# A change to a kernel

A Trainium2 kernel in raw Bass. Each change is traced through the code before it is run; then its result is given, and at the end why.

## The inputs

The reference program's inputs, by name, type and shape:

~~~text
L0_attn_x: float32 [16, 512, 128]
L0_attn_Wq: float32 [128, 128]
L0_attn_Wk: float32 [128, 128]
L0_attn_Wv: float32 [128, 128]
L0_attn_Wproj: float32 [128, 128]
L0_attn_lambda_q1: float32 [4]
L0_attn_lambda_k1: float32 [4]
L0_attn_lambda_q2: float32 [4]
L0_attn_lambda_k2: float32 [4]
L0_ffn_ln1_w: float32 [128]
L0_ffn_ln2_w: float32 [128]
L0_ffn_Wq: float32 [128, 128]
L0_ffn_Wk: float32 [128, 32]
L0_ffn_Wv: float32 [128, 32]
L0_ffn_Wo: float32 [128, 128]
L0_ffn_Wr: float32 [128, 8]
L0_ffn_Wg: float32 [8, 128, 256]
L0_ffn_Wu: float32 [8, 128, 256]
L0_ffn_Wd: float32 [8, 256, 128]
L1_attn_Wq: float32 [8, 128, 128]
L1_attn_bq: float32 [8, 128]
L1_attn_Wk: float32 [8, 128, 128]
L1_attn_bk: float32 [8, 128]
L1_attn_Wv: float32 [8, 128, 128]
L1_attn_bv: float32 [8, 128]
L1_attn_Wo: float32 [8, 128, 128]
L1_attn_bo: float32 [8, 128]
L1_attn_ln1_s: float32 [8, 128]
L1_attn_ln1_b: float32 [8, 128]
L1_attn_W1: float32 [8, 128, 512]
L1_attn_b1: float32 [8, 512]
L1_attn_W2: float32 [8, 512, 128]
L1_attn_b2: float32 [8, 128]
L1_attn_ln2_s: float32 [8, 128]
L1_attn_ln2_b: float32 [8, 128]
L1_ffn_fast_b: float32 [16, 16]
L1_ffn_w_fc: float32 [512, 128]
L1_ffn_w_proj: float32 [128, 512]
L1_ffn_u: float32 [512, 16]
L1_ffn_v: float32 [16, 128]
L1_ffn_gate: float32 []
~~~

## The kernel

This version passes the check below. Parts that the changes do not touch are left out, as marked.

~~~python
from contextlib import ExitStack
import concourse.bass as bass
from concourse import mybir
F32 = mybir.dt.float32
BF16 = mybir.dt.bfloat16
ALU = mybir.AluOpType
ACT = mybir.ActivationFunctionType
AX = mybir.AxisListType
P = 128
SEQ = 512
NT = SEQ // P
HD = 8
# ... lines 13 to 19 left out
HEAD_COLS = 1280
# ... lines 21 to 32 left out
def grouped_attention(nc, C, XT, H, R, NB):
    VD = 8
    KV = 4
    KR = 6 * HD
    RING = 5
    BUF = 3
    LATER = {0: (512, 384), 2: (896, 128), 1: (1024, 256)}
# ... lines 40 to 44 left out
    with ExitStack() as ctx:
        def sb(name, shape, dt=F32):
            return ctx.enter_context(nc.sbuf_tensor("ga_" + name, shape, dt))
        def sem(name):
            own.append(nc.alloc_semaphore(name="ga_" + name))
            return own[-1]
# ... lines 51 to 63 left out
        rotA = sb("rotA", [P, SEQ])
# ... lines 65 to 72 left out
        PT = sb("PT", [P, RING, 2, HEAD_COLS])
# ... lines 74 to 78 left out
        rsum = sb("rsum", [P, 4 * NT])
# ... lines 80 to 108 left out
        stq = nc.dram_tensor("ga_stq", (2, P, 6, SEQ), BF16, kind="Internal").ap()
        stk = nc.dram_tensor("ga_stk", (2, KV * HD, 6, SEQ), BF16, kind="Internal").ap()
# ... lines 111 to 135 left out
        kk_done = sem("kk_done")
        sum_copied = sem("sum_copied")
        rotated = sem("rotated")
        q_two = sem("q_two")
        k_two = sem("k_two")
        q_split = sem("q_split")
        k_split = sem("k_split")
        q_stored = sem("q_stored")
        k_stored = sem("k_stored")
        m_stored = sem("m_stored")
        q_loaded = sem("q_loaded")
        k_loaded = sem("k_loaded")
        m_loaded = sem("m_loaded")
        max_filled = sem("max_filled")
        max_taken = sem("max_taken")
        shift_ready = sem("shift_ready")
        m_turned = sem("m_turned")
        mT_copied = sem("mT_copied")
        scored = sem("scored")
        probs = sem("probs")
        av_ready = sem("av_ready")
        o_copied = sem("o_copied")
        o_turned = sem("o_turned")
        o_used = sem("o_used")
        y_ready = sem("y_ready")
        yT_filled = sem("yT_filled")
        yT_copied = sem("yT_copied")
        proj_filled = sem("proj_filled")
        sum_done = sem("sum_done")
        clipped = sem("clipped")
        squared = sem("squared")
        row_ready = sem("row_ready")
        h_turned = sem("h_turned")
        h_copied = sem("h_copied")
        logits_filled = sem("logits_filled")
        logits_taken = sem("logits_taken")
        sel_ready = sem("sel_ready")
        ranks_filled = sem("ranks_filled")
        ranks_taken = sem("ranks_taken")
        slots_ready = sem("slots_ready")
# ... lines 176 to 187 left out
        def pe_program(pe):
# ... lines 189 to 291 left out
                return qT[r, buf, pair, :], kT[r, buf, pair // 2, :]
            def mask(banks, turned):
                for half in range(2):
                    for i in range(2):
                        r = slice(64 * i, 64 * i + 64)
                        pe.matmul(banks[:, i, :].rearrange("p (a n) -> p a n", a=NT)[
                                      :, :, 64 * half:64 * half + 64],
                                  C["half_masks"][r, turned, half, :],
                                  C["identb"][r, r].unsqueeze(1).to_broadcast([64, NT, 64]),
                                  start=(half == 0), stop=False, skip_group_check=True)
            def score(n, part):
                u = 3 * n + part
                if n % 8 == 0 and part == 0:
                    pe.wait_ge(m_loaded, 32 * (n // 8 + 1))
                max_before = u + 3 * AHEAD - 2
                if max_before <= LAST_MAX:
                    pe.wait_ge(max_taken, max_before + 1)
                else:
                    pe.wait_ge(probs, u - 2)
                banks = score_banks(u)
                if part == 0:
                    mask(banks, 1)
                for j in ((0, 1, 2, 3), (0, 2), (1,))[part]:
                    for i in range(2):
                        q, k = operands(n, i, KR + 3)
                        bank = banks[:, i, :]
                        if part == 0:
                            o, cols, q0 = j * P, P, j * P
                        else:
                            o, cols = LATER[j]
                            o, q0 = o - 512 * part, SEQ - cols
                        last = pe.matmul(bank[:, o:o + cols], k[:, j * P:(j + 1) * P],
                                         q[:, q0:q0 + cols], start=(part > 0),
                                         stop=(part > 0 or j == 3), skip_group_check=True)
                last.then_inc(scored, 1)
            def max_scores(n, part):
                u = 3 * n + part
                if n % 8 == 0 and part == 0:
                    pe.wait_ge(q_loaded, 32 * (n // 8 + 1))
                    pe.wait_ge(k_loaded, 32 * (n // 8 + 1))
                score_before = u - 3 * AHEAD - 1
                if score_before >= 0:
                    pe.wait_ge(probs, score_before + 1)
                elif u >= 3:
                    pe.wait_ge(max_taken, u - 2)
                banks = max_banks(u)
                if part == 0:
                    mask(banks, 0)
                for a, o in ((0, 0), (1, P), (2, 2 * P), (3, 3 * P)) if part == 0 else (
                        (3, 0), (1, 3 * P)) if part == 1 else ((2, 0),):
                    for i in range(2):
                        q, k = operands(n, i, KR)
                        k0, cols = (a * P, P) if part == 0 else (0, a * P)
                        last = pe.matmul(banks[:, i, o:o + cols], q[:, a * P:(a + 1) * P],
                                         k[:, k0:k0 + cols], start=(part > 0),
                                         stop=(part > 0 or a == 3), skip_group_check=True)
                last.then_inc(max_filled, 1)
            def weigh(n, rounds):
                for r in rounds:
                    j, off = r // 2, r % 2
                    for c in range(4):
                        o, cols = LATER[j] if off else (j * P, P)
                        q0 = SEQ - cols if off else j * P
                        last = pe.matmul(O[32 * c:32 * c + 32, q0:q0 + cols],
                                         V[:, (n // 4) % BUF, j, n % 4, :],
                                         PT[:, (2 * n + c // 2) % RING, c % 2, o:o + cols],
# ... lines 358 to 362 left out
            for b in range(-3, NB + 2):
                p, c, c2, c3, r = b - 1, b + 1, b + 2, b + 3, b - 2
                for s in range(8):
                    n = 8 * b + s + 1
                    m = 8 * b + s + 1 + AHEAD
                    group = 4 * b + s // 2 - 1
                    attending, scanning = 0 <= n < 8 * NB, 0 <= m < 8 * NB and b > -2
                    weighing = 0 <= group < 4 * NB
# ... lines 371 to 376 left out
                    if s == 2 and exists(p):
                        turn_o(p, 3)
                    if s == 3 and exists(r):
                        rank(r)
                    if s == 4 and exists(b):
                        turn_o(b, 0)
                    if s == 5 and exists(c):
                        turn_max(c)
                    if s == 6 and exists(b):
                        turn_o(b, 1)
                    if s == 7 and exists(c3):
                        project_qs(c3)
                    if scanning:
                        max_scores(m, 0)
                    if weighing and s % 2 == 0:
                        pe.wait_ge(probs, 6 * group + 6)
                        if group:
                            pe.wait_ge(o_copied, group)
                        weigh(group, EARLY[0])
                    if weighing and s % 2 == 1:
                        weigh(group, DIAG[0])
                    if attending:
                        score(n, 1)
                    if scanning:
                        max_scores(m, 1)
                    if s == 0 and exists(c2):
                        sum_k(c2)
                    if s == 1 and exists(r):
                        route(r)
                    if s == 2 and exists(c2):
                        project_v(c2)
                    if s == 3 and exists(p):
                        turn_y(p)
                    if s == 4 and exists(p):
                        project_out(p)
                    if s == 5 and exists(c3):
                        turn_x(c3)
                    if s == 6 and exists(c3):
                        project_q(c3)
                    if s == 7 and exists(c3):
# ... lines 417 to 421 left out
                    if weighing and s % 2 == 0:
                        weigh(group, EARLY[1])
                    if weighing and s % 2 == 1:
                        weigh(group, DIAG[1]).then_inc(av_ready, 1)
# ... lines 426 to 429 left out
        def act_program(act):
# ... lines 431 to 454 left out
            def copy_o(b, g):
                n = 4 * b + g
                act.wait_ge(av_ready, n + 1)
                if n:
                    act.wait_ge(o_turned, n)
                act.activation(oT[:, :], O[:, :], ACT.Copy).then_inc(o_copied, 1)
# ... lines 461 to 476 left out
            def exponentials(n, part):
                u = 3 * n + part
                act.wait_ge(scored, u + 1)
                if part == 0 and n >= RING:
                    act.wait_ge(av_ready, (n - RING) // 2 + 1)
                lo, hi = ((0, 512), (512, 1024), (1024, 1280))[part]
                act.activation(PT[:, n % RING, :, lo:hi],
                               score_banks(u)[:, :, 0:hi - lo], ACT.Exp, scale=SCALE
                               ).then_inc(probs, 1)
            act.preload_act_table_set("natural_log_exp_and_others")
            act.wait_ge(zeroed, 1)
            for b in range(-3, NB + 2):
                p, c, c2, c3, r = b - 1, b + 1, b + 2, b + 3, b - 2
                for s in range(8):
                    n = 8 * b + s + 1
                    attending = 0 <= n < 8 * NB
                    if s == 0 and exists(p):
                        copy_o(p, 2)
                    if s == 2 and exists(p):
                        copy_o(p, 3)
                    if s == 4 and exists(b):
                        copy_o(b, 0)
                    if s == 6 and exists(b):
                        copy_o(b, 1)
# ... lines 501 to 522 left out
        def pool_program(pool):
# ... lines 524 to 554 left out
            def rotate(c):
                pool.wait_ge(sin_done, c + 1)
                pool.tensor_tensor(rotA[:, :], rotA[:, :], rotB[:, :], ALU.add).then_inc(rotated, 1)
# ... lines 558 to 569 left out
            def make_rows(p):
# ... lines 571 to 576 left out
                    pool.wait_ge(h_turned, p - 1)
                    pool.wait_ge(scattered[p % 2], 16 * 2 * NT * (p // 2))
                pool.tensor_scalar(rows[:, p % 2, :, P], token[:, :], float(SEQ * p), None, ALU.add)
                pool.tensor_tensor(rows[:, p % 2, :, 0:P], H[:, 4 * p:4 * p + 4, :],
                                   ss[:, :].unsqueeze(2).to_broadcast([P, NT, P]), ALU.mult
                                   ).then_inc(row_ready, 1)
            def scatter(r, j, tiles):
                done = 16 * 2 * NT * (r // 2)
                pool.wait_ge(row_ready, r + 1)
                if j == 0:
                    pool.wait_ge(slots_ready, r + 1)
                elif tiles[0] == 0:
                    pool.wait_ge(scattered[r % 2], done + 16 * NT)
                    pool.tensor_scalar(rows[:, r % 2, :, P], rows[:, r % 2, :, P],
                                       float(NTOK), None, ALU.add)
                    pool.drain()
                for t in tiles:
                    pool.indirect_dma_start(
                        xs[:, :], bass.IndirectOffsetOnAxis(ap=R["slot"][:, r % 2, j, t:t + 1], axis=0),
                        rows[:, r % 2, t, :], None).then_inc(scattered[r % 2], 16)
            scales(0)
            residual(0)
            scales(1)
            for b in range(-3, NB + 2):
                p, c2, c3, r = b - 1, b + 2, b + 3, b - 2
                for s in range(8):
                    if s == 0 and exists(c2):
                        rotate(c2)
                    if s == 1 and exists(c2):
                        third_q(c2)
                        third_k(c2)
                    if s == 3 and 2 <= c3 < NB:
                        scales(c3)
                        normalise(c3)
                    if s == 5 and 1 <= c3 < NB:
                        residual(c3)
                    if s == 5 and exists(p):
                        clip(p)
                    if s == 6 and exists(p):
                        make_rows(p)
                    if s >= 4 and exists(r):
                        scatter(r, s // 6, ((0, 1), (2, 3))[s % 2])
            for half in range(2):
                pool.wait_ge(scattered[half], 16 * 2 * NT * (NB // 2))
        def dve_program(v):
            def measure(c):
                if c:
                    v.wait_ge(h_ready, c)
                for t in range(NT):
                    v.bn_stats(stats[:, t, :], tile_of(XT, c, t))
                v.drain()
                for t in range(NT):
                    last = v.bn_aggr(mv[:, t, :], stats[:, t, :])
                last.then_inc(stats_ready, 1)
# ... lines 631 to 638 left out
            def cosines(c):
                v.wait_ge(q_filled, c + 1)
                v.tensor_tensor(rotA[:, :], M[:, :], rope[:, 0, :], ALU.mult).then_inc(cos_done, 1)
# ... lines 642 to 659 left out
            def split_q(c):
# ... lines 661 to 663 left out
                v.tensor_copy(partsQ[:, 0, :], rotA[:, :])
                v.drain()
                v.tensor_tensor(rotB[:, :], rotA[:, :], partsQ[:, 0, :], ALU.subtract)
# ... lines 667 to 704 left out
            def combine(b, g):
                v.wait_ge(o_turned, 4 * b + g + 1)
                o = M[:, :].rearrange("p (a d) -> p a d", d=32)
                v.reciprocal(rsum[:, :], o[:, :, VD])
# ... lines 709 to 712 left out
                shares = rsum[:, :].rearrange("p (t c) -> p t c", t=NT).unsqueeze(3)
                last = v.tensor_tensor(lanes, o[:, :, 0:VD].rearrange("p (t c) d -> p t c d", t=NT),
                                       shares.to_broadcast([P, NT, 4, VD]), ALU.mult)
# ... lines 716 to 725 left out
            def choose(r):
# ... lines 727 to 740 left out
                v.tensor_tensor(one[:, :, :, :].rearrange("p j t e -> p (j t) e"),
                                C["iota8"][:, :].unsqueeze(1).to_broadcast([P, 2 * NT, E]),
                                topf[:, :, :].rearrange("p j t -> p (j t)").unsqueeze(2
                                ).to_broadcast([P, 2 * NT, E]), ALU.is_equal)
# ... lines 745 to 747 left out
            def place(r):
                v.wait_ge(ranks_filled, r + 1)
                v.tensor_tensor(pos[:, :, :], M[:, 0:NT * E].rearrange("p (t e) -> p t e", t=NT),
                                run[:, :].unsqueeze(1).to_broadcast([P, NT, E]), ALU.add)
# ... lines 752 to 762 left out
            def make_plan():
# ... lines 764 to 769 left out
                v.tensor_tensor(over[:, 0:16, :].rearrange("p k e -> p e k"),
                                n.unsqueeze(2).to_broadcast([P, E, 16]),
                                steps.unsqueeze(1).to_broadcast([P, E, 16]), ALU.is_gt)
# ... lines 773 to 775 left out
                v.tensor_tensor(over[:, 0:E, :], tiles.unsqueeze(1).to_broadcast([P, E, E]),
# ... lines 777 to 780 left out
                v.tensor_tensor(over[:, :, :], below.unsqueeze(1).to_broadcast([P, TILES, E]),
                                tile_no.unsqueeze(2).to_broadcast([P, TILES, E]), ALU.is_le)
# ... lines 783 to 785 left out
                v.tensor_tensor(over[:, :, :], over[:, :, :],
                                tiles.unsqueeze(1).to_broadcast([P, TILES, E]), ALU.mult)
# ... lines 788 to 809 left out
            measure(0)
# ... lines 811 to 825 left out
            for b in range(-3, NB + 2):
                p, c, c2, c3, r = b - 1, b + 1, b + 2, b + 3, b - 2
                for s in range(8):
# ... lines 829 to 854 left out
                    if s == 6 and c3 == 0:
                        measure(1)
# ... lines 857 to 866 left out
                    if s == 2 and 2 <= c3 < NB:
                        measure(c3)
# ... lines 869 to 876 left out
        def sp_program(sp):
            def store_q(c):
# ... lines 879 to 881 left out
                sp.dma_start(stq[c % 2, :, 0:3, :], partsQ[:, 0:1, :].to_broadcast([P, 3, SEQ])
                             ).then_inc(q_stored, 16)
                sp.dma_start(stq[c % 2, :, 3:5, :], partsQ[:, 1:2, :].to_broadcast([P, 2, SEQ])
                             ).then_inc(q_stored, 16)
                sp.dma_start(stq[c % 2, :, 5:6, :], partsQ[:, 2:3, :]).then_inc(q_stored, 16)
            def store_k(c):
# ... lines 888 to 890 left out
                sp.dma_start(stk[c % 2, :, 0:3, :], partsK[:, 0:3, :]).then_inc(k_stored, 16)
                sp.dma_start(stk[c % 2, :, 3:5, :], partsK[:, 0:2, :]).then_inc(k_stored, 16)
                sp.dma_start(stk[c % 2, :, 5:6, :], partsK[:, 0:1, :]).then_inc(k_stored, 16)
            def load_q(c):
# ... lines 895 to 897 left out
                for e in range(2):
                    sp.dma_start(qT[64 * e:64 * e + KR, c % BUF, :, :],
                                 stq[c % 2].rearrange("(p e d) s n -> e (d s) p n", e=2, d=HD)[e]
                                 ).then_inc(q_loaded, 16)
            def load_k(c):
                sp.wait_ge(k_stored, 48 * (c + 1))
                for e in range(2):
                    sp.dma_start(kT[64 * e:64 * e + KR, c % BUF, :, :],
                                 stk[c % 2].rearrange("(g d) s n -> (d s) g n", d=HD)
# ... lines 907 to 931 left out
            for e in range(2):
                sp.dma_start(kT[64 * e + KR:64 * e + KR + 3, :, :, :].rearrange("p c g n -> p (c g) n"),
                             mT[0:3, :].unsqueeze(1).to_broadcast([3, BUF * KV, SEQ])
                             ).then_inc(ones_loaded, 16)
            sp.wait_ge(zeroed, 1)
            for k in range(SPARE):
                sp.dma_start(rows_of(xs, E * REGION + SEQ * k),
                             blank[:, :].unsqueeze(1).to_broadcast([P, NT, ROW])).then_inc(padded, 16)
# ... lines 940 to 950 left out
            for e in range(E):
                row = sp.value_load(R["pads"][0:1, e:e + 1], min_val=0, max_val=E * REGION)
                sp.dma_start(rows_of(xs, row), blank[:, :].unsqueeze(1).to_broadcast([P, NT, ROW])
# ... lines 954 to 963 left out
def diff_attention(nc, C, XT, NB):
    VD = 16
    KR = 6 * HD
    RING = 6
# ... lines 968 to 973 left out
    with ExitStack() as ctx:
        def sb(name, shape, dt=F32):
            return ctx.enter_context(nc.sbuf_tensor("da_" + name, shape, dt))
        def sem(name):
            own.append(nc.alloc_semaphore(name="da_" + name))
            return own[-1]
# ... lines 980 to 984 left out
        lam_s = sb("lam_s", [P, 8])
# ... lines 986 to 992 left out
        rotA = sb("rotA", [P, 2, SEQ])
        rotB = sb("rotB", [P, 2, SEQ])
        parts = sb("parts", [P, 2, 3, SEQ], BF16)
# ... lines 996 to 998 left out
        PT = sb("PT", [P, RING, 2, HEAD_COLS])
        oT = sb("oT", [P, SEQ])
        rsum = sb("rsum", [P, NT, 4])
# ... lines 1002 to 1004 left out
        stq = nc.dram_tensor("da_stq", (2, P, 6, SEQ), BF16, kind="Internal").ap()
        stk = nc.dram_tensor("da_stk", (2, P, 6, SEQ), BF16, kind="Internal").ap()
# ... lines 1007 to 1010 left out
        w_loaded = sem("w_loaded")
        x_loaded = [sem("x_loaded0"), sem("x_loaded1")]
        lam_sums = sem("lam_sums")
        lam_exps = sem("lam_exps")
        lam_ready = sem("lam_ready")
        zeroed = sem("zeroed")
        stats_ready = sem("stats_ready")
        rstd_ready = sem("rstd_ready")
        xn_ready = sem("xn_ready")
        xT_filled = sem("xT_filled")
        xT_copied = sem("xT_copied")
        filled = [sem("q_filled"), sem("k_filled")]
        turned_filled = [sem("qs_filled"), sem("ks_filled")]
        sq_ready = [sem("q_sq_ready"), sem("k_sq_ready")]
        cos_done = [sem("q_cos_done"), sem("k_cos_done")]
        sin_done = [sem("q_sin_done"), sem("k_sin_done")]
        rotated = [sem("q_rotated"), sem("k_rotated")]
        ss_filled = [sem("q_ss_filled"), sem("k_ss_filled")]
        ss_taken = [sem("q_ss_taken"), sem("k_ss_taken")]
        rs_ready = [sem("q_rs_ready"), sem("k_rs_ready")]
        normed = [sem("q_normed"), sem("k_normed")]
        two_ready = [sem("q_two_ready"), sem("k_two_ready")]
        split = [sem("q_split"), sem("k_split")]
        stored = [sem("q_stored"), sem("k_stored")]
        loaded = [[sem("q_loaded0"), sem("q_loaded1")], [sem("k_loaded0"), sem("k_loaded1")]]
        v_filled = sem("v_filled")
        v_taken = sem("v_taken")
        x_ready = sem("x_ready")
        shared_half = sem("shared_half")
        y_scored = sem("y_scored")
        probs_x = sem("probs_x")
        probs_y = sem("probs_y")
        masked = sem("masked")
        av_ready = sem("av_ready")
        o_copied = sem("o_copied")
        o_turned = sem("o_turned")
        o_used = sem("o_used")
        y_ready = sem("y_ready")
        yT_filled = sem("yT_filled")
        yT_copied = sem("yT_copied")
        proj_filled = sem("proj_filled")
        out_done = sem("out_done")
        Q, K = 0, 1
        def pe_program(pe):
# ... lines 1055 to 1180 left out
            def weigh(n, rounds):
                for r in rounds:
                    j, off = r // 2, r % 2
                    for c in range(4):
                        if off:
                            o, cols = later(c % 2)[j]
                        else:
                            o, cols = j * P, P
                        q0 = SEQ - cols if off else j * P
                        last = pe.matmul(O[32 * c:32 * c + 32, q0:q0 + cols],
                                         V[:, (n // 4) % 2, j, 2 * (n % 4) + c % 2, :],
                                         PT[:, (2 * n + c // 2) % RING, c % 2, o:o + cols],
# ... lines 1193 to 1210 left out
            for b in range(NB + 1):
                p, c, c2 = b - 1, b + 1, b + 2
                tail, now, then, next_but_one = b >= 1, b < NB, c < NB, c2 < NB
                for m in range(8):
                    n = 8 * b + m + 1
                    group = 4 * b + m // 2 - 1
                    weighing = 0 <= group < 4 * NB
# ... lines 1218 to 1225 left out
                    if m == 4 and tail:
                        turn_y(p)
                    if m == 5 and tail:
                        project_out(p)
                    if m == 6 and next_but_one:
                        project_q(c2)
                    if m == 7 and next_but_one:
                        project_k(c2)
                    if weighing and m % 2 == 0:
                        pe.wait_ge(probs_y, 2 * group + 2)
                        if group:
                            pe.wait_ge(o_copied, group)
                        weigh(group, EARLY[0])
                    if weighing and m % 2 == 1:
                        pe.wait_ge(masked, 2 * group + 2)
                        weigh(group, DIAG[0])
                    if n < 8 * NB:
                        score_later(n)
                    if m == 0 and tail:
                        turn_o2(p)
                    if m == 2 and tail:
# ... lines 1247 to 1249 left out
                    if m == 4 and now:
                        turn_o0(b)
                    if m == 5 and next_but_one:
                        turn_x(c2)
                    if m == 6 and now:
                        turn_o1(b)
                    if m == 7 and next_but_one:
                        project_qs(c2)
                    if weighing and m % 2 == 0:
                        weigh(group, EARLY[1])
                    if weighing and m % 2 == 1:
                        weigh(group, DIAG[1]).then_inc(av_ready, 1)
        def act_program(act):
# ... lines 1263 to 1291 left out
            def exp_diagonal(n):
                act.wait_ge(x_ready, n + 1)
                if n >= RING:
                    act.wait_ge(av_ready, (n - RING) // 2 + 1)
                act.activation(PT[:, n % RING, :, 0:512], SX[:, :, :], ACT.Exp, scale=SCALE
                               ).then_inc(probs_x, 1)
            def exp_later(n):
                act.wait_ge(y_scored, n + 1)
                act.activation(PT[:, n % RING, :, 512:HEAD_COLS],
# ... lines 1301 to 1305 left out
            act.activation(lam_s[:, 2:4], lam_s[:, 0:2], ACT.Exp).then_inc(lam_exps, 1)
# ... lines 1307 to 1317 left out
            for b in range(NB + 1):
                p, c, c2 = b - 1, b + 1, b + 2
                tail, then, next_but_one = b >= 1, c < NB, c2 < NB
                for m in range(8):
# ... lines 1322 to 1330 left out
                    if m == 6 and next_but_one:
                        square(c2, Q)
                    if m == 7 and next_but_one:
# ... lines 1334 to 1336 left out
                    if m == 4 and tail:
                        copy_yT(p)
                    if m == 5 and next_but_one:
                        copy_xT(c2)
        def pool_program(pool):
            def rsqrt_stats(c):
                pool.wait_ge(stats_ready, c + 1)
                pool.tensor_tensor(rstd[:, :], mv[:, :, 1], C["ln_eps"][:, :], ALU.add)
                pool.drain()
                pool.tensor_tensor(rstd[:, :], rstd[:, :], C["half"][:, 0:NT], ALU.pow
                                   ).then_inc(rstd_ready, 1)
            def rotate(c, x):
                pool.wait_ge(sin_done[x], c + 1)
                pool.tensor_tensor(rotA[:, x, :], rotA[:, x, :], rotB[:, x, :], ALU.add
                                   ).then_inc(rotated[x], 1)
            def third(c, x):
                pool.wait_ge(two_ready[x], c + 1)
                pool.tensor_tensor(parts[:, x, 2, :], rotB[:, x, :], parts[:, x, 1, :], ALU.subtract
                                   ).then_inc(split[x], 1)
            def mask(n):
                pool.wait_ge(probs_x, n + 1)
                d = PT[:, n % RING, :, 0:512].rearrange("p i (j q) -> p i j q", j=NT)
                pool.affine_select(d, d, [[0, 2], [0, NT], [1, P]], ALU.is_ge, 0.0, base=0,
                                   channel_multiplier=-1).then_inc(masked, 1)
            rsqrt_stats(0)
            rotate(0, Q)
            rotate(0, K)
            third(0, Q)
            third(0, K)
            rsqrt_stats(1)
            mask(0)
            for b in range(NB):
                c, c2 = b + 1, b + 2
                for m in range(8):
                    n = 8 * b + m + 1
                    if n < 8 * NB:
                        mask(n)
                    if m == 0 and c < NB:
                        rotate(c, Q)
                        rotate(c, K)
                    if m == 2 and c < NB:
                        third(c, Q)
                    if m == 3 and c < NB:
                        third(c, K)
                    if m == 4 and c2 < NB:
                        rsqrt_stats(c2)
        def dve_program(v):
            def measure(c):
                v.wait_ge(x_loaded[c % 2], 16 * (c // 2 + 1))
                for t in range(NT):
                    v.bn_stats(stats[:, t, :], tile_of(XT, c, t))
                v.drain()
                for t in range(NT):
                    last = v.bn_aggr(mv[:, t, :], stats[:, t, :])
                last.then_inc(stats_ready, 1)
            def centre(c):
                v.wait_ge(rstd_ready, c + 1)
                if c:
                    v.wait_ge(xT_filled, c)
                for t in range(NT):
                    last = v.tensor_scalar(xn[:, t, :], tile_of(XT, c, t), mv[:, t, 0:1],
                                           rstd[:, t:t + 1], ALU.subtract, ALU.mult)
                last.then_inc(xn_ready, 1)
            def cosines(c, x):
                v.wait_ge(filled[x], c + 1)
                v.wait_ge(sq_ready[x], c + 1)
                v.tensor_tensor(rotA[:, x, :], M[:, 0, :], rope[:, 0, :], ALU.mult
                                ).then_inc(cos_done[x], 1)
            def sines(c, x):
                v.wait_ge(turned_filled[x], c + 1)
                if c:
                    v.wait_ge(split[x], c)
                v.tensor_tensor(rotB[:, x, :], M[:, 1 - x, :], rope[:, 1, :], ALU.mult
                                ).then_inc(sin_done[x], 1)
            def split_two(c, x):
                v.wait_ge(rotated[x], c + 1)
                v.wait_ge(rs_ready[x], c + 1)
                v.tensor_tensor(rotA[:, x, :], rotA[:, x, :], rs[:, x, :], ALU.mult
                                ).then_inc(normed[x], 1)
                v.drain()
                if c:
                    v.wait_ge(stored[x], 48 * c)
                v.tensor_copy(parts[:, x, 0, :], rotA[:, x, :])
                v.drain()
                v.tensor_tensor(rotB[:, x, :], rotA[:, x, :], parts[:, x, 0, :], ALU.subtract)
                v.drain()
                v.tensor_copy(parts[:, x, 1, :], rotB[:, x, :]).then_inc(two_ready[x], 1)
            def copy_o(b, g):
                n = 4 * b + g
                v.wait_ge(av_ready, n + 1)
                if n:
                    v.wait_ge(o_turned, n)
                v.tensor_copy(oT[:, :], O[:, :]).then_inc(o_copied, 1)
            def combine(b, g):
                v.wait_ge(o_turned, 4 * b + g + 1)
                o = M[:, 0 if g in (0, 3) else 1, :]
                v.reciprocal(rsum[:, :, :], o.rearrange("p (t c d) -> p t c d", t=NT, c=4)[:, :, :, VD])
                v.drain()
                v.tensor_scalar(rsum[:, :, 2:4], rsum[:, :, 2:4], lam_s[:, 6:7], None, ALU.mult)
                v.drain()
                v.tensor_tensor(u[:, :, :, :].rearrange("p t c d -> p (t c) d"),
                                o.rearrange("p (a d) -> p a d", d=32)[:, :, 0:VD],
                                rsum[:, :, :].rearrange("p t c -> p (t c)").unsqueeze(2).to_broadcast(
                                    [P, 4 * NT, VD]), ALU.mult).then_inc(o_used, 1)
                v.drain()
                if g == 0 and b:
                    v.wait_ge(yT_filled, b)
                last = v.tensor_tensor(
                    y[:, :, 32 * g:32 * g + 32].rearrange("p t (c d) -> p t c d", c=2),
                    u[:, :, 0:2, :], u[:, :, 2:4, :], ALU.add)
                if g == 3:
                    last.then_inc(y_ready, 1)
                else:
                    v.drain()
            def add_out(p):
                v.wait_ge(proj_filled, p + 1)
                x = XT[:, 4 * p:4 * p + 4, :]
                v.tensor_tensor(x, M[:, 1, :].rearrange("p (t d) -> p t d", t=NT), x, ALU.add
                                ).then_inc(out_done, 1)
            v.memset(V[:, :, :, :, :], 0.0)
            v.drain()
            v.memset(V[:, :, :, :, VD:VD + 1], 1.0).then_inc(zeroed, 1)
            measure(0)
            centre(0)
            v.wait_ge(w_loaded, 16 * 8)
            v.tensor_tensor(lam[:, 0, :], lam[:, 0, :], lam[:, 1, :], ALU.mult)
            v.tensor_tensor(lam[:, 2, :], lam[:, 2, :], lam[:, 3, :], ALU.mult)
            v.drain()
            v.tensor_reduce(lam_s[:, 0:2], lam[:, 0:4:2, :], AX.X, ALU.add).then_inc(lam_sums, 1)
            v.wait_ge(lam_exps, 1)
            v.tensor_scalar(lam_s[:, 4:5], lam_s[:, 2:3], -1.0, None, ALU.mult)
            v.drain()
            v.tensor_tensor(lam_s[:, 5:6], lam_s[:, 3:4], lam_s[:, 4:5], ALU.add)
            v.drain()
            v.tensor_scalar(lam_s[:, 6:7], lam_s[:, 5:6], -C["lambda_init"], None, ALU.add)
            cosines(0, Q)
            cosines(0, K)
            sines(0, Q)
            sines(0, K)
            measure(1)
            split_two(0, Q)
            split_two(0, K)
            centre(1)
            cosines(1, Q)
            cosines(1, K)
            for b in range(NB + 1):
                p, c, c2 = b - 1, b + 1, b + 2
                tail, now, then, next_but_one = b >= 1, b < NB, c < NB, c2 < NB
                if then:
                    sines(c, Q)
                    sines(c, K)
                if tail:
                    combine(p, 2)
                    copy_o(p, 3)
                if then:
                    split_two(c, Q)
                if tail:
                    combine(p, 3)
                if then:
                    split_two(c, K)
                if now:
                    copy_o(b, 0)
                if next_but_one:
                    measure(c2)
                if now:
                    combine(b, 0)
                if next_but_one:
                    centre(c2)
                if tail:
                    add_out(p)
                if now:
                    copy_o(b, 1)
                if next_but_one:
                    cosines(c2, Q)
                if now:
                    combine(b, 1)
                if next_but_one:
                    cosines(c2, K)
                if now:
                    copy_o(b, 2)
        def sp_program(sp):
            def load_x(b):
                sp.dma_start(XT[:, 4 * b:4 * b + 4, :], C["x_dram"][b].rearrange("(t p) d -> p t d", p=P)
                             ).then_inc(x_loaded[b % 2], 16)
            def store_q(c):
                sp.wait_ge(split[Q], c + 1)
                if c >= 2:
                    sp.wait_ge(loaded[Q][1], 32 * (c - 1))
                sp.dma_start(stq[c % 2, :, 0:3, :], parts[:, Q, 0:1, :].to_broadcast([P, 3, SEQ])
                             ).then_inc(stored[Q], 16)
                sp.dma_start(stq[c % 2, :, 3:5, :], parts[:, Q, 1:2, :].to_broadcast([P, 2, SEQ])
                             ).then_inc(stored[Q], 16)
                sp.dma_start(stq[c % 2, :, 5:6, :], parts[:, Q, 2:3, :]).then_inc(stored[Q], 16)
            def store_k(c):
                sp.wait_ge(split[K], c + 1)
                if c >= 2:
                    sp.wait_ge(loaded[K][1], 32 * (c - 1))
                sp.dma_start(stk[c % 2, :, 0:3, :], parts[:, K, 0:3, :]).then_inc(stored[K], 16)
                sp.dma_start(stk[c % 2, :, 3:5, :], parts[:, K, 0:2, :]).then_inc(stored[K], 16)
                sp.dma_start(stk[c % 2, :, 5:6, :], parts[:, K, 0:1, :]).then_inc(stored[K], 16)
            def load(c, x, dram, T, half):
                if half == 0:
                    sp.wait_ge(stored[x], 48 * (c + 1))
                    if c >= 2:
                        sp.wait_ge(y_scored, 8 * (c - 1))
                for e in range(2):
                    sp.dma_start(
                        T[64 * e:64 * e + KR, c % 2, 4 * half:4 * half + 4, :],
                        dram[c % 2].rearrange("(p e d) s n -> e (d s) p n", e=2, d=HD)[e][
                            :, 4 * half:4 * half + 4, :]
                    ).then_inc(loaded[x][half], 16)
            load_x(0)
            sp.dma_start(w[:, :, :], C["a_w_dram"]).then_inc(w_loaded, 16)
            sp.dma_start(heads[:, :], C["heads_dram"]).then_inc(w_loaded, 16)
            sp.dma_start(rope[:, :, :], C["a_rope_dram"]).then_inc(w_loaded, 16)
            sp.dma_start(wout[:, :], C["a_wout_dram"]).then_inc(w_loaded, 16)
            for i in range(4):
                sp.dma_start(lam[:, i, :], C["lam_dram"][i].unsqueeze(0).to_broadcast([P, 4])
                             ).then_inc(w_loaded, 16)
            load_x(1)
            for c in range(NB):
                store_q(c)
                store_k(c)
                load(c, Q, stq, qT, 0)
                load(c, K, stk, kT, 0)
                load(c, Q, stq, qT, 1)
                load(c, K, stk, kT, 1)
# ... lines 1564 to 1594 left out
        def sem(name):
            own.append(nc.alloc_semaphore(name="moe_" + name))
            return own[-1]
# ... lines 1598 to 1739 left out
def collect(nc, C, XT, H, XC, R, NB):
    GR = 4
    own = []
    with ExitStack() as ctx:
        def sb(name, shape, dt=F32):
            return ctx.enter_context(nc.sbuf_tensor("tc_" + name, shape, dt))
        def sem(name):
            own.append(nc.alloc_semaphore(name="tc_" + name))
            return own[-1]
# ... lines 1749 to 1801 left out
        def pool_program(pool):
            def scale_first(b):
                pool.wait_ge(loaded[b % GR], 32 * (b // GR + 1))
                pool.tensor_tensor(g[:, b % GR, 0, :, :], g[:, b % GR, 0, :, :],
                                   R["share"][:, 1, NT * b:NT * b + NT].unsqueeze(2
                                   ).to_broadcast([P, NT, P]), ALU.mult).then_inc(first_scaled, 1)
# ... lines 1808 to 1825 left out
        def dve_program(v):
# ... lines 1827 to 1839 left out
            def measure(b):
                if b:
                    v.wait_ge(stats_ready, b)
                for t in range(NT):
                    v.bn_stats(stats[:, t, :], XT[:, NT * b + t, :])
                v.drain()
                if b >= 2:
                    v.wait_ge(rstd_ready, b - 1)
                for t in range(NT):
                    last = v.bn_aggr(mv[:, b % 2, t, :], stats[:, t, :])
                last.then_inc(stats_ready, 1)
            for b in range(NB):
                add_experts(b)
                measure(b)
# ... lines 1854 to 1877 left out
def load_ternary_weights(sp, C, W, w_loaded):
# ... lines 1879 to 1883 left out
    sp.dma_start(W["gate"][:, :], C["gate_dram"].to_broadcast([P, 1])).then_inc(w_loaded, 16)
def ternary_stage(nc, C, XT, XC, W, NB):
# ... lines 1886 to 1889 left out
    with ExitStack() as ctx:
# ... lines 1891 to 1894 left out
        def sem(name):
            return C["sems"].enter_context(nc.semaphore("ff_" + name))
# ... lines 1897 to 1922 left out
        stored = [sem("stored0"), sem("stored1")]
# ... lines 1924 to 1988 left out
        def pool_program(pool):
            def rsqrt_stats(c):
                pool.wait_ge(stats_ready, c + 1)
                pool.tensor_tensor(rstd[:, c % 2, :], mv[:, c % 2, :, 1], C["ln_eps"][:, :],
                                   ALU.add)
                pool.drain()
                pool.tensor_tensor(rstd[:, c % 2, :], rstd[:, c % 2, :], C["half"][:, 0:NT],
                                   ALU.pow).then_inc(rstd_ready, 1)
            rsqrt_stats(0)
            rsqrt_stats(1)
            for b in range(NB):
# ... lines 2000 to 2005 left out
                if b + 2 < NB:
                    rsqrt_stats(b + 2)
        def dve_program(v):
# ... lines 2009 to 2014 left out
            def measure(c):
                for t in range(NT):
                    v.bn_stats(stats[:, c % 2, t, :], XT[:, 4 * c + t, :])
                v.drain()
                for t in range(NT):
                    last = v.bn_aggr(mv[:, c % 2, t, :], stats[:, c % 2, t, :])
                last.then_inc(stats_ready, 1)
# ... lines 2022 to 2030 left out
            def give(b):
                v.wait_ge(y_filled, b + 1)
                if b >= 2:
                    v.wait_ge(stored[b % 2], 16 * (b // 2))
# ... lines 2035 to 2038 left out
            measure(0)
            centre(0)
            add_back(1)
            measure(1)
            centre(1)
            for b in range(NB):
# ... lines 2045 to 2050 left out
                if b + 2 < NB:
                    add_back(b + 2)
                    measure(b + 2)
# ... lines 2054 to 2058 left out
        with nc.Block() as block:
            @block.sync
            def _(sp):
                for b in range(NB):
                    sp.wait_ge(y_ready, b + 1)
                    sp.dma_start(C["out_dram"][b].rearrange("(t p) d -> p t d", p=P),
                                 yo[:, b % 2, :, :]).then_inc(stored[b % 2], 16)
                for par in range(2):
                    sp.wait_ge(stored[par], 16 * (NB // 2))
# ... lines 2068 to 2073 left out
def linear_blocks(nc, C, XC, NBLK, NB):
# ... lines 2075 to 2078 left out
    with ExitStack() as ctx:
# ... lines 2080 to 2083 left out
        def sem(name):
            return C["sems"].enter_context(nc.semaphore("lb_" + name))
# ... lines 2086 to 2115 left out
        Q = ps("Q", [P, 512])
        K = ps("K", [P, 512])
# ... lines 2118 to 2386 left out
        def pool_program(pool):
            def rsqrt_stats(i, ready, mv, out, done):
                pool.wait_ge(ready, i + 1)
                pool.tensor_tensor(out[:, :], mv[:, :, 1], eps[:, 0:1].to_broadcast([P, NT]), ALU.add)
                pool.drain()
                pool.tensor_tensor(out[:, :], out[:, :], C["half"][:, 0:NT], ALU.pow
                                   ).then_inc(done, 1)
            def part(g, old, on):
# ... lines 2395 to 2400 left out
                if on(4):
                    rsqrt_stats(g - 4, stats2_ready, mv2, rstd2, rstd2_ready)
                if on(1):
                    rsqrt_stats(g - 1, stats1_ready, mv1, rstd1, rstd1_ready)
# ... lines 2405 to 2431 left out
        def dve_program(v):
            def measure(M, stats, mv, ready):
                for t in range(NT):
                    v.bn_stats(stats[:, t, :], M[:, t * P:(t + 1) * P])
                v.drain()
                for t in range(NT):
                    last = v.bn_aggr(mv[:, t, :], stats[:, t, :])
                last.then_inc(ready, 1)
# ... lines 2440 to 2444 left out
            def part(g, old, on):
# ... lines 2446 to 2488 left out
                if on(4):
                    v.wait_ge(y2_turned, g - 4 + 1)
                    measure(M2, stats2, mv2, stats2_ready)
                if on(1):
                    v.wait_ge(y1_turned, g - 1 + 1)
                    measure(M1, stats1, mv1, stats1_ready)
# ... lines 2495 to 2506 left out
            def ternary(k):
# ... lines 2508 to 2520 left out
                if k == 1:
                    v.tensor_tensor(ti, w, rcp[:, 0:KC].unsqueeze(2).to_broadcast([P, KC, P]),
# ... lines 2523 to 2530 left out
                if k == 2:
# ... lines 2532 to 2536 left out
                    v.tensor_tensor(w, ti, scl[:, 0:KC].unsqueeze(2).to_broadcast([P, KC, P]),
# ... lines 2538 to 2573 left out
def layer_stack_kernel(nc, C):
    NB, NBLK = C["x_dram"].shape[0], C["bqkv_dram"].shape[0]
    NTILES = NB * NT
    with ExitStack() as sems, ExitStack() as ctx:
# ... lines 2578 to 2587 left out
        R = {"slot": sb("slot", [P, 2, 2, NT], mybir.dt.uint32),
# ... lines 2589 to 2591 left out
             "xs": nc.dram_tensor("moe_xs", (E * REGION + SPARE * SEQ, ROW), F32, kind="Internal").ap(),
             "ys": nc.dram_tensor("moe_ys", (2 * NTOK, P), F32, kind="Internal").ap()}
# ... lines 2594 to 2699 left out
~~~

## The check

Each version is built for the chip and then run in the instruction-level simulator with its race detector on. The run must end, and the outputs must be finite and agree with the reference within bounds. A version can fail by a data race, a semaphore race, a deadlock, NaN or inf, wrong values, a read of memory that it has not written, or a refusal by the build. The simulator fills memory that was never written with NaN and refuses most reads of bytes that still belong to an earlier tile.

## Change 1, to the kernel above

~~~diff
--- before.py
+++ after.py
@@ -153,6 +153,7 @@
         mT_copied = sem("mT_copied")
         scored = sem("scored")
         probs = sem("probs")
+        cleared = sem("cleared")
         av_ready = sem("av_ready")
         o_copied = sem("o_copied")
         o_turned = sem("o_turned")
@@ -309,8 +310,6 @@
                 else:
                     pe.wait_ge(probs, u - 2)
                 banks = score_banks(u)
-                if part == 0:
-                    mask(banks, 1)
                 for j in ((0, 1, 2, 3), (0, 2), (1,))[part]:
                     for i in range(2):
                         q, k = operands(n, i, KR + 3)
@@ -321,7 +320,7 @@
                             o, cols = LATER[j]
                             o, q0 = o - 512 * part, SEQ - cols
                         last = pe.matmul(bank[:, o:o + cols], k[:, j * P:(j + 1) * P],
-                                         q[:, q0:q0 + cols], start=(part > 0),
+                                         q[:, q0:q0 + cols], start=(part > 0 or j == 0),
                                          stop=(part > 0 or j == 3), skip_group_check=True)
                 last.then_inc(scored, 1)
             def max_scores(n, part):
@@ -394,6 +393,7 @@
                             pe.wait_ge(o_copied, group)
                         weigh(group, EARLY[0])
                     if weighing and s % 2 == 1:
+                        pe.wait_ge(cleared, 2 * group + 2)
                         weigh(group, DIAG[0])
                     if attending:
                         score(n, 1)
@@ -594,12 +594,19 @@
                     pool.indirect_dma_start(
                         xs[:, :], bass.IndirectOffsetOnAxis(ap=R["slot"][:, r % 2, j, t:t + 1], axis=0),
                         rows[:, r % 2, t, :], None).then_inc(scattered[r % 2], 16)
+            def clear_later(n):
+                pool.wait_ge(probs, 3 * n + 1)
+                d = PT[:, n % RING, :, 0:SEQ].rearrange("p i (j q) -> p i j q", j=NT)
+                pool.affine_select(d, d, [[0, 2], [0, NT], [1, P]], ALU.is_ge, 0.0, base=0,
+                                   channel_multiplier=-1).then_inc(cleared, 1)
             scales(0)
             residual(0)
             scales(1)
             for b in range(-3, NB + 2):
                 p, c2, c3, r = b - 1, b + 2, b + 3, b - 2
                 for s in range(8):
+                    if 0 <= 8 * b + s < 8 * NB:
+                        clear_later(8 * b + s)
                     if s == 0 and exists(c2):
                         rotate(c2)
                     if s == 1 and exists(c2):
~~~

### Trace

1. The diff by hunk.
 - `cleared`: a new semaphore in `grouped_attention`.
 - `score`: `mask(banks, 1)` is removed from part 0 (PSUM score banks).
 - `score`: `start` becomes `part > 0 or j == 0`.
 - `pe_program`: `pe.wait_ge(cleared, 2 * group + 2)` before `weigh(group, DIAG[0])`.
 - Pool: new `clear_later(n)`, an in-place `affine_select` on `PT[:, n % RING, :, 0:512]`.
 - Pool loop: `clear_later(8 * b + s)` opens each slot with 0 <= 8b+s < 8·NB.

2. Semaphore. `cleared` is made by the same `sem` helper and joins `own`. Its only increment is the `affine_select`, and its only wait is on PE. It rises by one per pair of heads, in Pool order, so a value of k means pairs 0 to k-1. The total of live semaphores cannot be formed from the printed lines; one more is small growth against the 256 that the Trainium skill gives per core.

3. Does part 0 still initialise its PSUM? The removed mask wrote columns 0..511 of each `banks[:, i, :]`, with `start=(half == 0)`. Now j=0, i=0 issues with start on bank 0, columns 0..127, and j=0, i=1 does the same on bank 1. The Trainium skill's PSUM page states that `first_mm` clears the bits of the whole 2 KiB bank in the quadrants written, and that a matmul without it overwrites where the bit is clear. The output has 128 partitions, so all four quadrants are cleared. Then j=1, 2, 3 write 128..255, 256..383 and 384..511 with start False onto clear bits: overwrite. All 512 columns are written before `exponentials` reads `0:512`. The stale-accumulation question closes on `start=(part > 0 or j == 0)`.

4. Did the removed block carry a wait? `mask` holds two loops of `pe.matmul` and no wait. The waits on `m_loaded`, `max_taken` and `probs` stand above it and remain, so the new first write into the bank still follows the last reader. The two row tiles i=0 and i=1 write different banks, since each `banks[:, i, :]` is 512 fp32, one full bank.

5. Is the select the right triangle? The stationary operand is `k[:, j*P:(j+1)*P]`, so PSUM partitions are keys and columns are queries. Columns j*P..j*P+127 hold the block of keys j against queries j (`q0 = j * P`). The expression is q - p with `is_ge`, so entries with query >= key stay and the rest become 0.0. The view `p i (j q)` has 2 x 4 x 128, agreeing with `[[0, 2], [0, NT], [1, P]]`. `LATER` columns, 512..1279, hold queries strictly after the key block and need no mask. `PT` is SBUF fp32, legal for Pool, and the select is element by element inside a partition, so the Q7 cores read nothing of each other's.

6. Is Pool's read ordered after ACT's write? `exponentials` increments `probs` once per part and waits for `scored` u+1, in u order. For n=0, `wait_ge(probs, 1)` is u=0, the part 0 write. For n=7 it is 22, meaning u=21 is done, pair 7's part 0. For the last pair 8·NB-1 it is 24·NB-2, u=24·NB-3, part 0 of that pair. Parts 1 and 2 write columns 512 and up, disjoint from the select.

7. Does PE read diagonals only after clearing? `weigh(group, ...)` uses pairs 2·group and 2·group+1 through `(2 * n + c // 2) % RING`. Group 0 waits for 2 (pairs 0, 1); group 5 for 12; group 4·NB-1 for 8·NB. `EARLY` and `DIAG` are defined in lines left out. `diff_attention` uses the names with `probs_y` before EARLY and `masked` before DIAG, which agrees with diagonal rounds lying in DIAG. `weigh(group, DIAG[1])` follows on the same queue.

8. Can ACT overwrite a ring slot still being cleared? Pair 5 reuses slot 0 and waits for `av_ready` 1, incremented by the last matmul of group 0, which PE issued after its wait for `cleared` 2. Pair 6 also waits for 1, and slot 1 belonged to pair 1. Pair 7 waits for 2, group 1, pairs 2 and 3. The chain select, PE, `av_ready`, ACT orders each reuse.

9. Does Pool order make a cycle? PE at (b, s odd) needs `cleared` 8b+s-1, that is `clear_later(8b+s-2)`, at Pool slot s-2. Pool there waits for ACT on pair 8b+s-2, which PE scored around slot s-3. For b=0, s=1, group -1 is not weighing. For b=0, s=3, group 0 needs pairs 0 and 1; pair 1 is cleared at Pool (0,1), after `rotate(2)`, fed by `project_qs` at PE (-1,7). At s=5 the needed clear(8b+3) lies after `third_k(c2)`, whose source `sum_k(c2)` is at PE (b,0). At s=7 clear(8b+5) lies after the slot-4 scatter, which needs `slots_ready` from `rank(r)` at PE (b,3).

10. The block's end: PE (b+1,1) needs clear(8b+7), after `clip(p)` and `make_rows(p)` at slots 5 and 6, fed by `project_out(p)` at PE (b,4). The second scatter waits only on DMAs already issued and `row_ready`. At the far end the last clear is at (NB-1, 7) and the last DIAG at (NB, 1). The other direction: `clear_later(8b+s)` delays Pool's slot s until PE passes about (b, s-1). The printed consumers, such as `turn_x(c3)` at slot 5 after `normalise(c3)` at slot 3, come later. Some waits inside DVE and ACT are in left-out lines; the printed lines show no cycle.

11. Values. `max_scores` still applies `mask(banks, 0)`, so the shift is a maximum over allowed keys only. Unmasked future scores may exceed it, making exp above 1 and, for a margin past about 88, inf in `PT`. Can that reach the output? `affine_select` replaces by 0.0 rather than multiplying, so an inf would be dropped before DIAG reads. Whether an inf could arise depends on the data, which is not printed; with HD = 8 ordinary scores stay far below that margin. The row sum comes from the same cleared `PT` through `V`'s ones column, so normalisation follows.

12. Weighing: initialisation, triangle, ring reuse and slot order all close. The riskiest new access is Pool's in-place write of `PT` between ACT and PE, closed by `pool.wait_ge(probs, 3 * n + 1)` and `pe.wait_ge(cleared, 2 * group + 2)`. What remains is exp overflow on masked entries and a cycle through unseen waits, both only possible. The forecast is a pass.

Verdict before the run: it passes the check (chance of passing: 77 in 100).

### Result

The version produced NaN or inf.

~~~text
NonfiniteError: dt.float32@ga_S_set:[[3072, 128], [1, 1024]]_acted has 605 nonfinite elements, 0.461578369140625%
~~~

## Trying a fix

The message names `ga_S_set` with 1024 columns on 128 partitions, the two 512-column banks of `exponentials` part 0; 605 of 131072 elements are 0.4616 percent. Removing `mask(banks, 1)` leaves future keys in that read, while `mask(banks, 0)` keeps the shift a maximum over allowed keys. Step 11 names this overflow but lets the later select excuse it; the check meets the `ACT.Exp` result first. A repair must bound part 0 before `ACT.Exp`. A maximum over future keys as well would let allowed weights underflow and row sums reach zero. Allowed scores are at most zero but for rounding, so clamping at zero, as minus Relu of the negated score, keeps them. Parts 1 and 2 hold only allowed keys.

~~~diff
--- before.py
+++ after.py
@@ -481,7 +481,11 @@
                     act.wait_ge(av_ready, (n - RING) // 2 + 1)
                 lo, hi = ((0, 512), (512, 1024), (1024, 1280))[part]
-                act.activation(PT[:, n % RING, :, lo:hi],
-                               score_banks(u)[:, :, 0:hi - lo], ACT.Exp, scale=SCALE
-                               ).then_inc(probs, 1)
+                weights = PT[:, n % RING, :, lo:hi]
+                source, factor = score_banks(u)[:, :, 0:hi - lo], SCALE
+                if part == 0:
+                    act.activation(weights, source, ACT.Relu, scale=-SCALE)
+                    act.drain()
+                    source, factor = weights, -1.0
+                act.activation(weights, source, ACT.Exp, scale=factor).then_inc(probs, 1)
             act.preload_act_table_set("natural_log_exp_and_others")
             act.wait_ge(zeroed, 1)
~~~

Part 0 now feeds `ACT.Exp` only values at or below zero, so nothing overflows, and `clear_later` still zeroes the future keys. The drain orders the Relu write before the in-place read, and `probs` rises only after both, so bank and ring reuse keep their order. No semaphore or memory is added. The risks are a shift in left-out lines that is not the plain maximum, and a cycle or race that the overflow hid. A pass is likely. Chance of passing: 82 in 100.

The patched version passed the check.

The run confirms that bounding part 0 before `ACT.Exp` removes the nonfinite result with the select still on Pool; the patched version was not run on a chip. The patch cures the fault by adding a Relu pass and a drain per pair of heads on ACT. The 1024 columns in the message do not by themselves name part 0, since part 1 also reads two banks of 512 columns; part 0 follows because the mask was removed there and because bounding part 0 alone removed the fault. "Allowed scores are at most zero but for rounding" rests on left-out shift lines: likely, and supported by the agreeing values, not proven.

## Why change 1 failed

The deciding rule is the check's: a version fails by NaN or inf, and the message names an activation result (`_acted`), not an output, so a later discard does not excuse it. Before the change `mask(banks, 1)` protected these lines: forbidden scores were pushed down before `ACT.Exp`. `diff_attention` masks after exp, but its q and k are normalised first (`rs`, `normed`).

On a chip, `affine_select` would likely drop the inf; it was not run.

The trace in hindsight. Step 11 reached the mechanism and then dismissed it. "with HD = 8 ordinary scores stay far below that margin" was assumed: no printed line bounds q or k in `grouped_attention`. The printed code points the other way. This attention pays for a full maximum pass (`max_scores`, `max_taken`, `shift_ready`), whereas `diff_attention`, which normalises with `rs`, shows no such pass in its printed lines and masks after exp. That contrast suggests that scores here need a shift, and a shift taken over allowed keys protects only allowed keys.

Step 11 asked of an inf, "Can that reach the output?", where for this check the deciding question was whether one arises at all; it answered that one only by the assumption above. Step 12 then ranked the overflow as merely possible.

The recounted semaphore values hold: 22 for pair 7, 12 for group 5, and `av_ready` 1 for pair 6. The start flags of step 3 hold as well. The possible cycle that step 12 left open did not show: the patched version keeps Pool's wait on `probs` in `clear_later` and PE's wait on `cleared`, and its run ended.

To carry over. When a causal mask moves from before an exponential to after it, check which keys the subtracted maximum covers; if it covers only allowed keys, it does not bound the masked entries, and unless something else bounds them the exp result itself can be inf, whatever later discards it.
